# A change to a kernel

A Trainium2 kernel in raw Bass. Each change is traced through the code before it is run; then its result is given, and at the end why.

## The inputs

The reference program's inputs, by name, type and shape:

~~~text
L0_attn_a_x: float32 [8, 512, 256]
L0_attn_a_w_qkv: float32 [256, 768]
L0_attn_a_w_out: float32 [256, 256]
L0_attn_a_pos_bias: float32 [44, 16]
L0_attn_a_scale_embed: float32 [44, 16]
L0_attn_a_if_gain: float32 [16]
L0_attn_b_Wq: float32 [256, 256]
L0_attn_b_bq: float32 [256]
L0_attn_b_Wk: float32 [256, 256]
L0_attn_b_bk: float32 [256]
L0_attn_b_Wv: float32 [256, 256]
L0_attn_b_bv: float32 [256]
L0_attn_b_Wo: float32 [256, 256]
L0_attn_b_bo: float32 [256]
L0_ffn_enc_W: float32 [256, 512]
L0_ffn_enc_b: float32 [512]
L0_ffn_s2c_W: float32 [512, 64]
L0_ffn_s2c_b: float32 [64]
L0_ffn_rW1: float32 [64, 64]
L0_ffn_rb1: float32 [64]
L0_ffn_rW2: float32 [64, 8]
L0_ffn_rb2: float32 [8]
L0_ffn_We1: float32 [8, 64, 256]
L0_ffn_be1: float32 [8, 256]
L0_ffn_We2: float32 [8, 256, 64]
L0_ffn_be2: float32 [8, 64]
L0_ffn_c2s_W: float32 [64, 512]
L0_ffn_c2s_b: float32 [512]
L0_ffn_dec_W: float32 [512, 256]
L0_ffn_dec_b: float32 [256]
L0_ffn_ln_g: float32 [256]
L0_ffn_ln_b: float32 [256]
~~~

## The kernel

This version passes the check below. Parts that the changes do not touch are left out, as marked.

~~~python
import concourse.bass as bass
from concourse import mybir
from concourse.alu_op_type import AluOpType as ALU
from contextlib import ExitStack
from collections import namedtuple
import numpy as np
P = 128
NB, T, D = 8, 512, 256
TT = T // P
KD = D // P
H, HD = 16, 16
HS = 32
HV = HD + 1
VW = H * HV + HS - HV
HPT = P // HD
NEAR = 41
SLOTS = [NEAR - 1 - s for s in range(NEAR)] + [96, 128, 384]
REF_OF = [NEAR - 1 - s for s in range(NEAR)] + [42, 41, 43]
J = len(SLOTS)
GROUP_J = [16, 16, 12]
NG = len(GROUP_J)
PAD = 384
BW = P + NEAR - 1
FF, M, E, EH = 512, 64, 8, 256
# ... lines 25 to 37 left out
def columns(names):
    at, n = {}, 0
    for name, w in names:
        at[name] = (n, n + w)
        n += w
    return at, n
AT, KEPT_W = columns(PACK_A + PACK_B)
AT_S, SETUP_W = columns(PACK_S)
A_W = sum(w for _, w in PACK_A)
S_W = SETUP_W - E * EH
Call = namedtuple("Call", "stage nth batch layer")
# ... lines 49 to 60 stand in the diff
def runs(q):
    near = [n for n in SETS[q] if slot(n) < NEAR]
    return [near] + [[n] for n in SETS[q] if slot(n) >= NEAR]
QUADS = H // 4
STACK = [(0, 0), (0, 1), (0, 2), (1, 0), (1, 1), (2, 0)]
SHARE = [[(0,), (1,), (2,), (3,)], [(0,), (1,), (2,), (3,)], [(0, 1), (2, 3)], [(0, 1, 2, 3)]]
STEPS = [(g, k) for g in range(QUADS) for k in range(TT)]
# ... lines 68 to 82 left out
class Phases:
    def __init__(self):
        self.table = {}
    def put(self, name, *blocks):
        before = None
        for engine, us, *needs in blocks:
            self.table.setdefault(name, []).append(Block(engine, us, ([(name, before)] if before else []) + needs))
            before = engine
# ... lines 91 to 105 left out
def local_phases():
# ... lines 107 to 109 left out
    def project(m):
        p.put(("qk", m), ("PE", 1.72, *turned), ("ACT", 0.48))
    def values(n):
        p.put(("v", n), ("PE", 1.72, *turned), ("ACT", 0.48))
    project(0)
    project(2)
    between = {0: lambda: project(1), 1: lambda: project(3), 2: lambda: values(0), 5: lambda: values(1)}
# ... lines 117 to 124 stand in the diff
        if q in between:
            between[q]()
        if q == 8:
            p.put("shift", ("SP", 2.5, ("v", 1, "ACT")), ("DMA", 4.0))
    for kind, i in TILES:
        if kind == "tS":
# ... lines 131 to 181 left out
        needs = [("mT", g // 2, "DMA")]
# ... lines 183 to 274 left out
ATTENTION, EXPERT_CALLS = calls()
# ... lines 276 to 280 left out
def between_calls(u, name, engine):
    at, first = {"A": ATTENTION, "B": ATTENTION, "F": EXPERT_CALLS}.get(u.stage, []), (name, engine)
    n = at.index(u) if at else 0
    prev = at[n - 1] if n > 0 else None
    needs = []
# ... lines 286 to 294 left out
        needs.append(([f for f in EXPERT_CALLS if f[2:] == (u.batch - HOMES, 1)][0], "load", "DMA"))
    if u.stage == "B" and first == ("stats", "DVE"):
        needs.append(([f for f in EXPERT_CALLS if f[2:] == (u.batch, 0)][0], "close", "DVE"))
    if not prev or u.stage == "setup":
        return needs
    for same in [x for x in at[:n] if x.stage == u.stage][-1:]:
        if u.stage == "A":
            if first == (("qk", 0), "PE"):
# ... lines 303 to 348 stand in the diff
def fills_of(stage, phase):
    kind = phase[0] if isinstance(phase, tuple) else phase
    if kind == "turn":
        return [("xnT", phase[1])], "ACT"
# ... lines 353 to 355 left out
    if kind == "prod":
        q = phase[1]
        hf, g, _, r = PRODUCTS[SETS[q][0]]
# ... lines 359 to 384 left out
def ordered():
# ... lines 386 to 388 left out
    for u in every:
        for name, of in (tables[u.stage] if u.stage in tables else expert_phases(u.layer)).items():
            if name == "load" and u.batch + HOMES >= NB:
                continue
            for b in of:
                needs = [(u, x[0] if len(x) == 2 else x[:-1], x[-1]) for x in b.needs]
                blocks[u, name, b.engine] = b.us
                waiting[u, name, b.engine] = needs + between_calls(u, name, b.engine)
                queues.setdefault(b.engine, {}).setdefault(line_of(u, name), []).append((u, name, b.engine))
    followers = {x: [] for x in blocks}
    for x, needs in waiting.items():
        for y in needs:
            followers[y].append(x)
    for of in queues.values():
# ... lines 403 to 406 left out
    def ranked(x):
        stack = [x]
# ... lines 409 to 423 left out
    def start_of(x):
        u, name, engine = x
# ... lines 426 to 439 left out
        return sorted((0.0 if x is None else done[x], n) for n, x in enumerate(reader_of) if x is None or x in done)
# ... lines 441 to 443 left out
        for e, of in queues.items():
# ... lines 445 to 458 left out
        (t, _), x = best
# ... lines 460 to 475 left out
ORDER, FILLS = ordered()
# ... lines 477 to 481 left out
PARITY = ("_even", "_odd")
NORM = {"var": 1, "rstd": 1, "xn_ready": TT, "norm_step": 2}
SIGNALS = {
    "A": {
        **NORM, "vs_shifted": 64, "prod_made": len(SETS),
        "prod_used": len(SETS) - 2 * NG, "pa_ready": TT,
        "band_written_even": 16 * TT // 2, "band_written_odd": 16 * TT // 2,
        "band_read_even": 16 * TT // 2, "band_read_odd": 16 * TT // 2, "far_ready": TT, "oN_ready": TT,
# ... lines 490 to 497 stand in the diff
    "F": {
        **NORM, "var_2": 1, "rstd_2": 1, "lgd_ready": 1, "gexp_ready": 1, "gates_ready": 1, "dect_ready": TT,
        "moe_ready": 1, "cont_lo_ready": 1, "x_ready": 1, "dve_step": 19,
    },
}
def build(nc, x_dram, kept_dram, setup_dram, out_dram):
# ... lines 504 to 506 left out
    band_dram = nc.dram_tensor("band", (TT, P * (BW + 1) * H), fp32, kind="Internal").ap()
    maxima_dram = nc.dram_tensor("maxima", (2, 3, HPT, T), bf16, kind="Internal").ap()
    stack_dram = nc.dram_tensor("stacks", (2, len(STACK), P, KD * T), bf16, kind="Internal").ap()
    ctx = ExitStack()
    with ctx:
        def sb(name, shape, dt=fp32):
            return ctx.enter_context(nc.sbuf_tensor(name, shape, dt))
# ... lines 514 to 531 left out
        q_bias = sb("q_bias", [P, KD])
# ... lines 533 to 536 left out
        pair_sel = sb("pair_sel", [P, E // 2, P], bf16)
        ones_b = sb("ones_b", [P, P], bf16)
        is_slot = sb("is_slot", [P, NG * P], bf16)
        ahead = sb("ahead", [P, T], bf16)
# ... lines 541 to 547 stand in the diff
            a = taken.get(of, 0) if at is None else at
            taken[of] = a + n
            assert taken[of] <= ARENA[of], taken[of]
# ... lines 551 to 584 stand in the diff
        taken["F"] = KF * T
        hid_at = taken["F"]
        hid = part(RH * T, "F").rearrange("p (r t) -> p r t", r=RH)
        after_hid = taken["F"]
        xn_f = part(TT * D, "F", at=hid_at).rearrange("p (i c) -> p i c", i=TT)
        xnT_f = part(KD * T, "F").rearrange("p (k t) -> p k t", k=KD)
# ... lines 591 to 597 left out
        same = part(TT * E * E, "F").rearrange("p (i e f) -> p i e f", i=TT, e=E)
# ... lines 599 to 609 left out
        def c(name, a=0, n=None):
            lo, hi = AT[name]
            return kept[:, lo + a:hi if n is None else lo + a + n]
        def c3(name, k):
            return c(name).rearrange("p (k n) -> p k n", k=k)
        def s_only(name):
            lo, hi = AT_S[name]
# ... lines 617 to 625 left out
        sem = {s: {n: ctx.enter_context(nc.semaphore(f"{s}_{n}")) for n in names} for s, names in SIGNALS.items()}
        x_loaded, y_stored = ([ctx.enter_context(nc.semaphore(f"{n}_{k}")) for k in range(HOMES)]
                              for n in ("x_loaded", "y_stored"))
        pack_a_loaded, pack_b_loaded, pack_s_loaded, setup_dve, setup_pool, setup_pe, setup_band = (
            ctx.enter_context(nc.semaphore(n)) for n in ("pack_a_loaded", "pack_b_loaded", "pack_s_loaded", "setup_dve",
                                                         "setup_pool", "setup_pe", "setup_band"))
        SETTLED = (pack_a_loaded, 16)
        def nth(u, name, k):
            return sem[u.stage][name], u.nth * SIGNALS[u.stage][name] + k
        def place(u, name, of=free):
            n, _ = FILLS[u, name]
            return bank[n], of[n]
        def bank_full(u, name):
            n, before = FILLS[u, name]
            return full[n], before + 1
        def bank_read(u, name):
            n, before = FILLS[u, name]
            return free[n], before + 2
        def bank_free(u, name):
            n, before = FILLS[u, name]
            return free[n], before + 1
        def latest(u, names):
            last = {FILLS[u, name][0]: name for name in sorted(names, key=lambda x: FILLS[u, x][1])}
            return list(last.values())
        def covered(u, name, others):
            return [x for x in latest(u, others) if FILLS[u, x][0] != FILLS[u, name][0]]
        def products_used(u, q):
            if q % 4 == 3:
                return bank_full(u, ("sT", q // 4))
            return nth(u, "prod_used", q - q // 4 + 1)
        def step_done(u, n):
            g, k = STEPS[n]
            return bank_full(u, ("oT", g)) if k == TT - 1 else nth(u, "pv_done", 3 * g + k + 1)
# ... lines 659 to 662 left out
        def rows_of(dram, batch):
            return dram[batch:batch + 1].rearrange("o (i p) n -> p (o i) n", p=P)
        def x_home(u):
            return x_of[u.batch % HOMES]
# ... lines 667 to 675 stand in the diff
            def load_x(batch):
                k = batch % HOMES
                sp.dma_start(x_of[k][:], rows_of(x_dram, batch)).then_inc(x_loaded[k], 16)
            sp.dma_start(kept[:, 0:A_W], kept_dram[:, 0:A_W]).then_inc(pack_a_loaded, 16)
# ... lines 680 to 687 left out
            for i in range(TT):
                sp.dma_start(band_dram[i, :].rearrange("(t r w) -> t r w", t=P, r=8),
                             kT[:, 0:1, 0:w].broadcast_to([P, 8, w])).then_inc(setup_band, 16)
            sp.wait_ge(pack_a_loaded, 16)
            def write_band(u, k):
                sp.wait_ge(*SETTLED)
                sp.wait_ge(*nth(u, "pa_ready", k + 1))
                dst = band_dram[k, :].rearrange("(t r) -> t r", t=P)[:, 0:NEAR * H]
                sp.dma_start(dst, p_nat[:, k % 2, 0:NEAR, :].rearrange("p j h -> p (j h)")
                             ).then_inc(sem["A"]["band_written" + PARITY[k % 2]], 16)
            def read_band(u, k):
                sp.wait_ge(*SETTLED)
                sp.wait_ge(*nth(u, "band_written" + PARITY[k % 2], 16 * (k // 2 + 1)))
# ... lines 701 to 705 left out
                sp.dma_start(band[:, k % 2, :, :].rearrange("p s h -> p (s h)"), src
                             ).then_inc(sem["A"]["band_read" + PARITY[k % 2]], 16)
            def local_attention(u, name):
                if name == "shift":
                    before = attention_before(u)
                    sp.wait_ge(*SETTLED)
                    sp.wait_ge(*bank_read(u, ("v", 0)))
                    sp.wait_ge(*bank_read(u, ("v", 1)))
                    if before:
                        sp.wait_ge(*bank_full(before, ("oT", QUADS - 1)))
                        if before.stage == "A":
                            sp.wait_ge(*nth(before, "far_ready", TT))
                    vs_shifted = sem["A"]["vs_shifted"]
                    sp.dma_start(v_96[0:96, 1:TT], V[32:P, 0:TT - 1, 0:H * HV]).then_inc(vs_shifted, 16)
                    sp.dma_start(v_96[96:P, :], V[0:32, :, 0:H * HV]).then_inc(vs_shifted, 16)
# ... lines 721 to 727 left out
            def causal_attention(u, name):
                kind, n = name
                if kind == "out":
                    sp.wait_ge(*SETTLED)
                    sp.wait_ge(*nth(u, ("hi_ready", "mid_ready", "lo_ready")[n], 4))
                    for side in range(2):
# ... lines 734 to 759 stand in the diff
                    sp.dma_start(maxima_dram[n].rearrange("s h t -> (s h) t"), max_T[0:3 * HPT, n, :]
# ... lines 761 to 768 stand in the diff
                if name == "store":
                    sp.wait_ge(*nth(u, "x_ready", 1))
                    sp.dma_start(rows_of(out_dram, u.batch), x_of[k][:]).then_inc(y_stored[k], 16)
                else:
# ... lines 773 to 778 left out
        def _(pool):
# ... lines 780 to 785 left out
            nc.gpsimd.memset(heads(V[:])[:, :, :, HD:HV], 1.0).then_inc(setup_pool, 1)
            nc.gpsimd.memset(heads(V_b[:])[:, :, :, HD:HV], 1.0).then_inc(setup_pool, 1)
            pool.wait_ge(setup_pool, 7)
            def power(u, norm, which=""):
                pool.wait_ge(*nth(u, "var" + which, 1))
                nc.gpsimd.tensor_tensor(norm.rstd[:], norm.var[:], minus_half[:], ALU.pow
                                        ).then_inc(sem[u.stage]["rstd" + which], 1)
            step = {u: 0 for u in ATTENTION if u.stage == "A"}
            def link(u, ins):
                step[u] += 1
                ins.then_inc(sem["A"]["pool_step"], 1)
                pool.wait_ge(*nth(u, "pool_step", step[u]))
            def far_terms(u, i):
# ... lines 799 to 801 left out
                if i >= 2:
                    pool.wait_ge(*nth(u, "oN_ready", i - 1))
# ... lines 804 to 818 left out
                last.then_inc(sem["A"]["far_ready"], 1)
# ... lines 820 to 831 left out
        def _(act):
            act.wait_ge(setup_dve, ATTN_SETUP)
            def read_xnT(u, norm, k):
                act.wait_ge(*bank_full(u, ("xnT", k)))
                ps, read = place(u, ("xnT", k))
                nc.scalar.copy(norm.xnT[:, k, :], ps[:]).then_inc(read, 1)
# ... lines 838 to 842 left out
            def local_attention(u, name):
# ... lines 844 to 846 left out
                elif kind == "qk":
# ... lines 848 to 850 left out
                    nc.scalar.copy(dst, ps[:]).then_inc(read, 1)
                elif kind == "v":
                    act.wait_ge(*bank_full(u, name))
                    ps, read = place(u, name)
                    nc.scalar.copy(heads(V[:])[:, 2 * i:2 * i + 2, :, 0:HD],
                                   ps[:].rearrange("p (i h d) -> p i h d", i=2, h=H)).then_inc(read, 1)
                elif kind == "sT":
# ... lines 858 to 860 left out
                    nc.scalar.activation(sT[0:rows, i, :], ps[0:rows, :], ACT.Identity,
                                         bias=c("pos_bias", i, 1)[0:rows, :]).then_inc(read, 1)
                elif kind == "p":
                    act.wait_ge(*bank_read(u, ("tS", i, 0)))
                    act.wait_ge(*bank_read(u, ("tS", i, 1)))
                    nc.scalar.activation(p_nat[:, i % 2], p_nat[:, i % 2], ACT.Exp
                                         ).then_inc(sem["A"]["pa_ready"], 1)
# ... lines 868 to 873 left out
                elif kind == "oT":
                    act.wait_ge(*bank_full(u, name))
                    ps, read = place(u, name)
                    nc.scalar.copy(oTs[:, i % 2, :], ps[:]).then_inc(read, 1)
                else:
                    read_oNT(u, i)
            def causal_attention(u, name):
                kind, n = name[0:2]
# ... lines 882 to 897 stand in the diff
                    nc.scalar.copy(max_T[0:3 * HPT, n, :], ps[0:3 * HPT, 0:T // 2].bitcast(bf16)).then_inc(read, 1)
                elif kind == "ST":
                    m = name[2]
                    g, k = STEPS[n]
# ... lines 902 to 909 stand in the diff
                                         ps[:, 0:len(cols) * w].rearrange("p (c q) -> p c q", c=len(cols)),
                                         ACT.Exp).then_inc(read, 1)
                elif kind == "oT":
                    act.wait_ge(*bank_full(u, name))
                    ps, read = place(u, name)
                    nc.scalar.copy(oT_all[:, n, :], ps[:]).then_inc(read, 1)
                else:
                    read_oNT(u, n)
            def experts(u, name):
# ... lines 919 to 926 left out
                elif kind == "cont":
# ... lines 928 to 930 left out
                    nc.scalar.activation(cont_hi, ps[:], ACT.Identity, bias=s2c_bias[:]).then_inc(read, 1)
                elif kind == "rh":
                    act.wait_ge(*bank_full(u, "rh"))
                    ps, read = place(u, "rh")
                    nc.scalar.activation(rh[0:M, :], ps[0:M, :], ACT.Tanh, bias=c("rb1")[0:M, :]).then_inc(read, 1)
                elif kind == "hid":
# ... lines 937 to 940 left out
                    nc.scalar.activation(hid[:, n % RH, :], ps[:], ACT.Relu, bias=c("be1", n, 1)).then_inc(read, 1)
                elif kind == "gexp":
                    act.wait_ge(*nth(u, "lgd_ready", 1))
                    nc.scalar.activation(lgd, lgd, ACT.Exp).then_inc(sem["F"]["gexp_ready"], 1)
                elif kind == "gT":
                    act.wait_ge(*bank_full(u, name))
                    ps, read = place(u, name)
                    nc.scalar.copy(gT[0:3 * E, :], ps[0:3 * E, 0:T // 2].bitcast(bf16)).then_inc(read, 1)
                elif kind == "gb":
# ... lines 950 to 953 left out
                    nc.scalar.copy(gb[:, n % 2, :], ps[:]).then_inc(read, 1)
# ... lines 955 to 963 left out
                                             ).then_inc(sem["F"]["dect_ready"], 1)
# ... lines 965 to 968 left out
        def _(dve):
# ... lines 970 to 1015 left out
            def normalised(u, src, norm):
                dve.wait_ge(*nth(u, "rstd", 1))
                before = attention_before(u) if u.stage != "F" else None
                if before:
                    for x in latest(before, [("xnT", k) for k in range(KD)]):
                        dve.wait_ge(*bank_full(before, x))
                    if before.stage == "B":
                        dve.wait_ge(*nth(before, "split_written", 16 * 2 * len(STACK)))
                for i in range(TT):
                    nc.vector.tensor_scalar(norm.xn[:, i, :], src[:, i, :], norm.mv[:, i, 0:1], norm.rstd[:, i:i + 1],
                                            ALU.subtract, ALU.mult).then_inc(sem[u.stage]["xn_ready"], 1)
            def softmax_local(u, i):
                if i >= 2:
                    dve.wait_ge(*nth(u, "band_written" + PARITY[i % 2], 16 * (i // 2)))
                    dve.wait_ge(*nth(u, "far_ready", i - 1))
                halves = []
                for hf in range(2):
                    dve.wait_ge(*bank_full(u, ("tS", i, hf)))
# ... lines 1034 to 1043 left out
            def normalise_local(u, i):
                dve.wait_ge(*bank_full(u, ("on", i)))
# ... lines 1046 to 1049 left out
                dve.wait_ge(*nth(u, "far_ready", i + 1))
                on = oN[:, i % 2, :].rearrange("p (h d) -> p h d", h=H)
                nc.vector.tensor_tensor(on, o[:, :, 0:HD], far[:, i % 2], ALU.add).then_inc(read, 1)
                dve.wait_ge(*bank_read(u, ("on", i)))
                nc.vector.tensor_tensor(on, on, den[:, i % 2, :].unsqueeze(2).broadcast_to([P, H, HD]), ALU.mult
                                        ).then_inc(sem["A"]["oN_ready"], 1)
            def local_attention(u, name):
                x_ = x_home(u)
                kind, i = name[0:2] if isinstance(name, tuple) else (name, 0)
                if kind == "stats":
                    dve.wait_ge(x_loaded[u.batch % HOMES], 16 * (u.batch // HOMES + 1))
                    moments(u, x_, norms["AB"], EPS)
                elif kind == "xn":
# ... lines 1063 to 1083 stand in the diff
                    softmax_local(u, i)
                elif kind == "far_den":
                    dve.wait_ge(*nth(u, "pa_ready", i + 1))
                    link(u, nc.vector.tensor_reduce(
                        far_den[:, i % 2], p_nat[:, i % 2, NEAR:J, :].rearrange("p j h -> p h j"), AX, ALU.add))
# ... lines 1089 to 1097 left out
                else:
                    dve.wait_ge(*bank_full(u, name))
                    ps, read = place(u, name)
                    nc.vector.tensor_tensor(x_[:, i, :], ps[:, 0:D], x_[:, i, :], ALU.add).then_inc(read, 1)
                    if i == TT - 1:
                        dve.wait_ge(*bank_read(u, name))
            def causal_attention(u, name):
                x_ = x_home(u)
                kind, n = name[0:2] if isinstance(name, tuple) else (name, 0)
                if kind == "stats":
                    moments(u, x_, norms["AB"], EPS)
                elif kind == "xn":
                    normalised(u, x_, norms["AB"])
                elif kind == "qk":
# ... lines 1112 to 1119 stand in the diff
                    for i in range(2):
                        ins = nc.vector.tensor_tensor(
                            heads(V_b[:])[:, 2 * n + i, :, 0:HD], ps[:, i * D:(i + 1) * D].rearrange("p (h d) -> p h d", h=H),
                            c("bv").rearrange("p (h d) -> p h d", h=H), ALU.add)
# ... lines 1124 to 1130 stand in the diff
                    ps, read = place(u, name)
                    for i, at in MAX_FILLS[name[2]]:
                        s = ps[:, at:at + (i + 1) * P]
                        ins = nc.vector.tensor_tensor_reduce(
                            out=s, in0=s, in1=causal[:, (TT - 1 - i) * P:T], scale=-1.0, scalar=BIG, op0=ALU.add,
                            op1=ALU.min, accum_out=neg_max[:, n, i:i + 1])
                    ins.then_inc(read, 1)
                elif kind == "mx":
# ... lines 1139 to 1145 left out
                    nc.vector.tensor_tensor(max_parts[:, n, :, 2, :], rest, max_parts[:, n, :, 1, :],
                                            ALU.subtract).then_inc(sem["B"]["maxima_ready"], 1)
                elif kind == "on":
# ... lines 1149 to 1152 left out
                    on = oN[:, n % 2, :].rearrange("p (h d) -> p h d", h=H)
                    nc.vector.tensor_tensor(on, o[:, :, 0:HD], den[:, n % 2, :].unsqueeze(2).broadcast_to([P, H, HD]),
                                            ALU.mult).then_inc(read, 1)
                else:
                    dve.wait_ge(*bank_full(u, name))
                    ps, read = place(u, name)
                    nc.vector.tensor_tensor(x_[:, n, :], ps[:, 0:D], x_[:, n, :], ALU.add).then_inc(read, 1)
                    dve.wait_ge(*bank_read(u, name))
                    link(u, nc.vector.tensor_tensor(x_[:, n, :], x_[:, n, :], c("bo"), ALU.add))
            def rank_experts(u):
# ... lines 1163 to 1167 left out
                nc.vector.tensor_tensor(lgd[:], lg[:], lmax[:].unsqueeze(2).broadcast_to([P, TT, E]),
                                        ALU.subtract).then_inc(sem["F"]["lgd_ready"], 1)
                other = lg[:].unsqueeze(2).broadcast_to([P, TT, E, E])
                own = lg[:].unsqueeze(3).broadcast_to([P, TT, E, E])
                before = c("before").rearrange("p (e f) -> p e f", e=E).unsqueeze(1).broadcast_to([P, TT, E, E])
# ... lines 1173 to 1189 left out
                                        ).then_inc(sem["F"]["gates_ready"], 1)
# ... lines 1191 to 1200 left out
                                            ).then_inc(sem["F"]["cont_lo_ready"], 1)
# ... lines 1202 to 1220 left out
                            ins.then_inc(sem["F"]["moe_ready"], 1)
# ... lines 1222 to 1243 left out
                    ins.then_inc(sem["F"]["x_ready"], 1)
# ... lines 1245 to 1275 left out
        def _(pe):
# ... lines 1277 to 1296 left out
            def values(u, n, w):
                pe.wait_ge(*bank_free(u, ("v", n)))
                ps, full_ = place(u, ("v", n), full)
                for i in range(2):
                    at = (2 * n + i) * P
# ... lines 1302 to 1305 left out
            def output(u, kind, i, src, w):
# ... lines 1307 to 1314 left out
                elif kind == "oNT":
                    if u.stage == "A":
                        pe.wait_ge(*nth(u, "oN_ready", i + 1))
# ... lines 1318 to 1327 left out
            def turn_scores(u, i):
                for hf in range(2):
                    for x in covered(u, ("tS", i, hf), [("sT", hf * NG + g) for g in range(NG)]):
                        pe.wait_ge(*bank_read(u, x))
                    pe.wait_ge(*bank_free(u, ("tS", i, hf)))
# ... lines 1333 to 1338 left out
            def local_attention(u, name):
# ... lines 1340 to 1350 left out
                elif kind == "prod":
                    hf, g, _, r = PRODUCTS[SETS[i][0]]
                    sums = ("sT", hf * NG + g)
                    if r == 0:
                        pe.wait_ge(*bank_free(u, sums))
                    ps, full_ = place(u, sums, full)
                    pe.wait_ge(*nth(u, "prod_made", i + 1))
# ... lines 1358 to 1364 stand in the diff
                    else:
                        rows, cut = GROUP_J[g] * HPT, max(SLOTS[slot(n)] for k in SETS[i - 3:i + 1] for n in k)
                        nc.tensor.matmul(ps[0:rows, 0:cut], is_slot[:, g * P:g * P + rows], ahead[:, 0:cut],
                                         start=False, stop=True, skip_group_check=True).then_inc(full_, 1)
                elif kind == "tS":
                    turn_scores(u, i)
                elif kind == "pA":
# ... lines 1372 to 1374 left out
                    if q == 0:
                        pe.wait_ge(*nth(u, "band_read" + PARITY[i % 2], 16 * (i // 2 + 1)))
# ... lines 1377 to 1410 left out
            def turn_maxima(u, hf):
                pe.wait_ge(*nth(u, "maxima_ready", hf + 1))
                pe.wait_ge(*bank_free(u, ("mT", hf)))
                ps, full_ = place(u, ("mT", hf), full)
                nc.tensor.matmul(ps[:, 0:P], ident_b[:], causal[:, 0:P], start=True, stop=True)
                for i in range(TT):
                    ins = nc.tensor.transpose(ps[0:3 * HPT, i * P // 2:(i + 1) * P // 2].bitcast(bf16),
                                              max_parts[:, hf, i, :, :].rearrange("p s h -> p (s h)"), ident_b[:])
                ins.then_inc(full_, 1)
            def causal_attention(u, name):
# ... lines 1421 to 1442 stand in the diff
                def weigh_values(n):
                    if n == 0:
                        for x in latest(u, [("v", 0), ("v", 1)]):
                            pe.wait_ge(*bank_read(u, x))
                    g, k = STEPS[n]
# ... lines 1448 to 1451 left out
                    if k == 0:
                        pe.wait_ge(*bank_free(u, ("oT", g)))
                    for col in range(4):
                        ins = nc.tensor.matmul(ps_o[HS * col:HS * (col + 1), k * P:T], V_b[:, k, columns_of(4 * g + col)],
                                               p_T[:, n % RS, col, 0:w], start=k == 0, stop=k == TT - 1,
                                               skip_group_check=True)
                    ins.then_inc(full_o if k == TT - 1 else sem["B"]["pv_done"], 1)
# ... lines 1459 to 1479 left out
            def experts(u, name):
# ... lines 1481 to 1532 left out
                else:
# ... lines 1534 to 1537 left out
                    for i in range(2):
                        at = (2 * n + i) * P
# ... lines 1540 to 1556 left out
def lay_out(a):
# ... lines 1558 to 1565 left out
    A, B, F = ({k[len(p):]: v for k, v in a.items() if k.startswith(p)} for p in ("L0_attn_a_", "L0_attn_b_", "L0_ffn_"))
# ... lines 1567 to 1572 left out
    bias = np.zeros((P, 2, NG), np.float32)
    for g, n in enumerate(GROUP_J):
        for j in range(n):
            at = slice(j * HPT, (j + 1) * HPT)
# ... lines 1577 to 1617 left out
~~~

## The check

Each version is built for the chip and then run in the instruction-level simulator with its race detector on. The run must end, and the outputs must be finite and agree with the reference within bounds. A version can fail by a data race, a semaphore race, a deadlock, NaN or inf, wrong values, a read of memory that it has not written, or a refusal by the build. The simulator fills memory that was never written with NaN and refuses most reads of bytes that still belong to an earlier tile.

## Change 1, to the kernel above

~~~diff
--- before.py
+++ after.py
@@ -49,12 +49,8 @@
 Block = namedtuple("Block", "engine us needs")
 PRODUCTS = [(hf, g, col, r) for hf in range(2) for g in range(NG) for r in range(4) for col in range(GROUP_J[g] // 4)]
 RQ = 4
-RS = 2
 SETS = [[n for n, p in enumerate(PRODUCTS) if (p[0], p[1], p[3]) == (hf, g, r)]
         for hf in range(2) for g in range(NG) for r in range(4)]
-SET_AT = [q % 2 if q < 6 else (q - 4) % RQ for q in range(len(SETS))]
-USED_BY = [max((k for k in range(q) if SET_AT[k] == SET_AT[q]), default=None) for q in range(len(SETS))]
-FIRST_OF = [SET_AT.index(r) for r in range(RQ)]
 def slot(n):
     _, g, col, r = PRODUCTS[n]
     return 16 * g + 4 * col + r
@@ -117,8 +113,8 @@
     for q, of in enumerate(SETS):
         hf, g, _, r = PRODUCTS[of[0]]
         needs = [("qk", hf, "ACT"), ("qk", KD + hf, "ACT")]
-        if USED_BY[q] is not None:
-            needs.append(("prod", USED_BY[q], "PE"))
+        if q >= RQ:
+            needs.append(("prod", q - RQ, "PE"))
         p.put(("prod", q), ("DVE", 0.067 * len(runs(q)) + 0.534 * len(of), *needs), ("PE", 0.86 if r < 3 else 1.12 if g == NG - 1 else 0.98))
         if r == 3:
             p.put(("sT", hf * NG + g), ("ACT", 0.58, ("prod", q, "PE")))
@@ -303,46 +299,33 @@
                 needs.append((same, ("prod", len(SETS) - 1), "PE"))
             if first == (("v", 0), "PE"):
                 needs.append((same, ("oNT", TT - 1), "PE"))
-            if first == (("prod", 0), "DVE"):
-                needs.append((same, ("oT", TT - 1), "PE"))
-        else:
-            if first == (("turn", 0), "PE"):
-                needs.append((same, ("on", TT - 1), "PE") if prev.stage == "A" else (same, ("S", H - 1, 2), "PE"))
-            if first == (("v", 0), "PE"):
-                needs.append((same, ("PV", len(STEPS) - 1), "PE"))
+        elif first == (("v", 0), "PE"):
+            needs.append((same, ("PV", len(STEPS) - 1), "PE"))
     if first == ("stats", "DVE"):
         needs.append((prev, "xn", "DVE"))
     if first == ("xn", "DVE"):
         needs.append((prev, ("turn", 1), "PE"))
         if prev.stage == "B":
             needs.append((prev, ("out", 2), "DMA"))
-    if first == (("turn", 0), "PE"):
-        needs.append((prev, ("v", 1), "PE"))
     if engine == "PE" and name in (("on", 0), ("on", 1)):
         needs.append((prev, ("oNT", name[1] + 2), "PE"))
     if engine == "PE" and name in (("oNT", 0), ("oNT", 1)):
         needs.append((prev, ("pr", name[1] + 2), "PE"))
-    if u.stage == "A" and prev.stage == "B":
-        if engine == "DVE" and name[0] == "prod" and name[1] in FIRST_OF:
-            needs.append((prev, ("ST", TT * SET_AT[name[1]] + TT - 1, 0), "PE"))
-        if first in ((("tS", 0), "PE"), ("shift", "SP")):
-            needs.append((prev, ("PV", len(STEPS) - 1), "PE"))
-    if u.stage == "B" and prev.stage == "A":
-        if first == (("stack", 0), "SP"):
-            needs.append((prev, ("oT", TT - 1), "PE"))
-        if first == (("mx", 0), "DVE"):
-            needs.append((prev, ("on", TT - 1), "DVE"))
-    if u.stage == prev.stage == "B":
-        if engine == "SP" and name[0] == "stack":
-            needs.append((prev, ("PV", TT * name[1] + TT - 1), "PE"))
-        if engine == "PE" and name[0] == "ST" and name[1] < RS and name[2] == 0:
-            needs.append((prev, ("PV", len(STEPS) - RS + name[1]), "PE"))
-        if first == (("mT", 0), "PE"):
-            needs.append((prev, ("ST", len(STEPS) // 2, 0), "PE"))
-        if first == (("PV", 0), "PE"):
-            needs.append((prev, ("on", TT - 1), "PE"))
-        if first == (("on", 0), "PE"):
-            needs.append((prev, ("pr", TT - 1), "DVE"))
+    if first == (("turn", 0), "PE"):
+        needs.append((prev, ("v", 1), "PE"))
+    if first == (("qk", 0), "PE"):
+        needs.append((prev, ("pr", TT - 1), "DVE") if prev.stage == u.stage else
+                     (prev, ("tS", TT - 1), "DVE") if u.stage == "B" else (prev, ("out", 2), "DMA"))
+    if u.stage == "A" and first == (("prod", 0), "DVE"):
+        needs.append((prev, ("on", TT - 1), "PE"))
+    if u.stage == "A" and first == ("shift", "SP"):
+        needs.append((prev, ("oT", TT - 1), "ACT"))
+    if u.stage == "B" and first == (("stack", 0), "SP"):
+        needs.append((prev, ("oT", TT - 1), "PE" if prev.stage == "A" else "ACT"))
+        if prev.stage == "A":
+            needs.append((prev, ("far", TT - 1), "POOL"))
+    if u.stage == "B" and first == (("S", 0, 0), "DVE"):
+        needs.append((prev, ("on", TT - 1), "DVE"))
     return needs
 BANKS = 8
 SETUP_BANKS = (5, 6)
@@ -490,8 +473,8 @@
         "dve_step": 20, "pool_step": 8,
     },
     "B": {
-        **NORM, "hi_ready": 4, "mid_ready": 4, "lo_ready": 4,
-        "split_written": 16 * 2 * len(STACK), **{"stack_read_" + str(g): 48 for g in range(QUADS)}, "maxima_ready": 2,
+        **NORM, "hi_ready": 4, "mid_ready": 4, "lo_ready": 4, "ones_set": 16,
+        "split_written": 16 * 2 * len(STACK), **{"stack_read_" + str(g): 32 for g in range(QUADS)}, "maxima_ready": 2,
         "maxima_written_even": 16, "maxima_written_odd": 16, "maxima_read_even": 16, "maxima_read_odd": 16,
         "pv_done": 12, "max_step": 6, "dve_step": 8,
     },
@@ -541,7 +524,7 @@
         oN = sb("oN", [P, 2, D])
         oNT = sb("oNT", [P, 2, KD, P])
         den = sb("den", [P, 2, H])
-        ARENA = {"AB": 18208, "F": 8890}
+        ARENA = {"AB": 15300, "F": 8890}
         arena = {k: sb("arena_" + k, [P, n]) for k, n in ARENA.items()}
         taken = {}
         def part(n, of="AB", at=None):
@@ -551,34 +534,36 @@
             return arena[of][:, a:a + n]
         xn_ab = sb("xn", [P, TT, D])
         xnT_ab = sb("xnT", [P, KD, T])
-        STACKS, WEIGHTS, FRONT, SUMS, SCORES, SMALL = 0, 8192, 11328, 12288, 14400, 17472
-        prod = [part(4 * T, at=STACKS + 4 * r * T).rearrange("p (c t) -> p c t", c=4) for r in range(RQ)]
-        band = part(2 * BW * H, at=STACKS).rearrange("p (r s h) -> p r s h", r=2, s=BW)
+        prod = [part(4 * T, at=4 * r * T).rearrange("p (c t) -> p c t", c=4) for r in range(2)]
+        taken["AB"] = 10 * T
+        band = part(2 * BW * H, at=0).rearrange("p (r s h) -> p r s h", r=2, s=BW)
+        sT_at = taken["AB"]
+        sT = part(2 * NG * T).rearrange("p (g t) -> p g t", g=2 * NG)
+        prod.extend(part(4 * T).rearrange("p (c t) -> p c t", c=4) for _ in range(2))
+        assert len(prod) == RQ
+        p_nat = part(2 * J * H, at=sT_at + 2 * NG * T).rearrange("p (r j h) -> p r j h", r=2, j=J)
         ptA = part(H * P).rearrange("p (h t) -> p h t", h=H)
         ptB = part(H * (NEAR - 1)).rearrange("p (h t) -> p h t", h=H)
-        assert taken["AB"] <= WEIGHTS
-        stacks = part(2 * H * T // 2, at=STACKS).bitcast(bf16).rearrange("p (g s h t) -> p g s h t", g=QUADS, s=2, h=4)
-        p_nat = part(2 * J * H, at=WEIGHTS).rearrange("p (r j h) -> p r j h", r=2, j=J)
         v_near = part((TT - 1) * VW).rearrange("p (i w) -> p i w", i=TT - 1)
-        far = part(2 * D).rearrange("p (r h d) -> p r h d", r=2, h=H)
+        qk32 = part(4 * T, at=sT_at).rearrange("p (m t) -> p m t", m=4)
+        hi = part(4 * T // 2).bitcast(bf16).rearrange("p (m t) -> p m t", m=4)
+        mid = xnT_ab[:].rearrange("p k t -> p (k t)").bitcast(bf16).rearrange("p (m t) -> p m t", m=4)
+        lo = xn_ab[:].rearrange("p i c -> p (i c)").bitcast(bf16).rearrange("p (m t) -> p m t", m=4)
+        split = [hi, mid, lo]
+        RS = 2
+        p_T = part(RS * 4 * T, at=0).rearrange("p (r c q) -> p r c q", r=RS, c=4)
+        oT_all = part(QUADS * T).rearrange("p (g t) -> p g t", g=QUADS)
+        q_st = part(H * T // 2).bitcast(bf16).rearrange("p (h t) -> p h t", h=H)
+        k_st = part(H * T // 2).bitcast(bf16).rearrange("p (h t) -> p h t", h=H)
+        after_stacks = taken["AB"]
+        neg_max = part(TT * H).rearrange("p (h i) -> p h i", h=H)
+        max_parts = part(2 * TT * 3 * HPT // 2).bitcast(bf16).rearrange("p (f i s h) -> p f i s h", f=2, i=TT, s=3)
+        max_rest = part(TT * H).rearrange("p (h i) -> p h i", h=H)
+        max_T = part(T).bitcast(bf16).rearrange("p (f t) -> p f t", f=2)
+        far = part(2 * D, at=after_stacks).rearrange("p (r h d) -> p r h d", r=2, h=H)
         far_t = part(D).rearrange("p (h d) -> p h d", h=H)
         mx = part(TT * H).rearrange("p (i h) -> p i h", i=TT)
         far_den = part(2 * H).rearrange("p (r h) -> p r h", r=2)
-        assert taken["AB"] <= FRONT
-        p_T = part(RS * 4 * T, at=WEIGHTS).rearrange("p (r c q) -> p r c q", r=RS, c=4)
-        oT_all = part(QUADS * T, at=SUMS).rearrange("p (g t) -> p g t", g=QUADS)
-        sT = part(2 * NG * T, at=SCORES).rearrange("p (g t) -> p g t", g=2 * NG)
-        qk32_of, hi_of = [], []
-        for at in (FRONT, SCORES):
-            qk32_of.append(part(4 * T, at=at).rearrange("p (m t) -> p m t", m=4))
-            hi_of.append(part(4 * T // 2).bitcast(bf16).rearrange("p (m t) -> p m t", m=4))
-        assert taken["AB"] <= SMALL
-        mid = xnT_ab[:].rearrange("p k t -> p (k t)").bitcast(bf16).rearrange("p (m t) -> p m t", m=4)
-        lo = xn_ab[:].rearrange("p i c -> p (i c)").bitcast(bf16).rearrange("p (m t) -> p m t", m=4)
-        neg_max = part(TT * H, at=SMALL).rearrange("p (h i) -> p h i", h=H)
-        max_parts = part(2 * TT * 3 * HPT // 2).bitcast(bf16).rearrange("p (f i s h) -> p f i s h", f=2, i=TT, s=3)
-        max_rest = part(TT * H).rearrange("p (h i) -> p h i", h=H)
-        max_T = part(T).bitcast(bf16).rearrange("p (f t) -> p f t", f=2)
         t_enc = part(KF * T, "F").rearrange("p (m t) -> p m t", m=KF)
         t_moe = t_enc
         cont = part(T, "F", at=0)
@@ -667,9 +652,6 @@
         def attention_before(u):
             n = ATTENTION.index(u)
             return ATTENTION[n - 1] if n > 0 else None
-        def parts_of(u):
-            away = int(attention_before(u).stage == "B")
-            return qk32_of[away], hi_of[away]
         block = ctx.enter_context(nc.Block())
         @block.sync
         def _(sp):
@@ -734,26 +716,25 @@
                         for slot_, parts in enumerate(STACK):
                             if parts[side] == n:
                                 sp.dma_start(stack_dram[side, slot_].rearrange("p (m t) -> p m t", m=KD),
-                                             (parts_of(u)[1], mid, lo)[n][:, side * KD:(side + 1) * KD, :]
+                                             split[n][:, side * KD:(side + 1) * KD, :]
                                              ).then_inc(sem["B"]["split_written"], 16)
                 elif kind == "stack":
-                    before = attention_before(u)
-                    sp.wait_ge(*SETTLED)
-                    if before.stage == "B":
-                        sp.wait_ge(*step_done(before, TT * n + TT - 1))
-                    elif n == 0:
-                        sp.wait_ge(*bank_full(before, ("oT", TT - 1)))
                     if n == 0:
+                        before = attention_before(u)
+                        sp.wait_ge(*SETTLED)
+                        sp.wait_ge(*bank_full(before, ("oT", QUADS - 1)))
+                        if before.stage == "A":
+                            sp.wait_ge(*nth(before, "far_ready", TT))
+                        sp.dma_start(k_st[6 * HD:6 * HD + 3, :, :].rearrange("p h (n t) -> p (h n) t", t=P),
+                                     ones_b[0:3, :].unsqueeze(1).broadcast_to([3, H * TT, P])
+                                     ).then_inc(sem["B"]["ones_set"], 16)
                         sp.wait_ge(*SETTLED)
                         sp.wait_ge(*nth(u, "split_written", 16 * 2 * len(STACK)))
-                    arrived = sem["B"]["stack_read_" + str(n)]
-                    for side in range(2):
+                    for side, st in enumerate([q_st, k_st]):
                         rows_ = stack_dram[side].rearrange("s p c -> (s p c)").rearrange(
                             "(r h t) -> r h t", r=len(STACK) * HD, h=H)
-                        sp.dma_start(stacks[0:len(STACK) * HD, n, side, :, :], rows_[:, 4 * n:4 * n + 4, :]
-                                     ).then_inc(arrived, 16)
-                    sp.dma_start(stacks[6 * HD:6 * HD + 3, n, 1, :, :].rearrange("p h (n t) -> p (h n) t", t=P),
-                                 ones_b[0:3, :].unsqueeze(1).broadcast_to([3, 4 * TT, P])).then_inc(arrived, 16)
+                        sp.dma_start(st[0:len(STACK) * HD, 4 * n:4 * n + 4, :], rows_[:, 4 * n:4 * n + 4, :]
+                                     ).then_inc(sem["B"]["stack_read_" + str(n)], 16)
                 else:
                     sp.wait_ge(*SETTLED)
                     sp.wait_ge(*bank_read(u, ("mT", n)))
@@ -761,8 +742,8 @@
                                  ).then_inc(sem["B"]["maxima_written" + PARITY[n]], 16)
                     sp.wait_ge(*SETTLED)
                     sp.wait_ge(*nth(u, "maxima_written" + PARITY[n], 16))
-                    sp.dma_start(stacks[6 * HD:6 * HD + 3, 2 * n:2 * n + 2, 0, :, :],
-                                 maxima_dram[n].rearrange("s (g h) t -> s g h t", g=2)).then_inc(sem["B"]["maxima_read" + PARITY[n]], 16)
+                    sp.dma_start(q_st[6 * HD:6 * HD + 3, n * HPT:(n + 1) * HPT, :], maxima_dram[n]
+                                 ).then_inc(sem["B"]["maxima_read" + PARITY[n]], 16)
             def experts(u, name):
                 k = u.batch % HOMES
                 sp.wait_ge(*SETTLED)
@@ -882,16 +863,20 @@
                 if kind == "turn":
                     read_xnT(u, norms["AB"], n)
                 elif kind == "qk":
+                    if n == 0 and attention_before(u).stage == "A":
+                        before = attention_before(u)
+                        for x in latest(before, [("tS", TT - 1, hf) for hf in range(2)]):
+                            act.wait_ge(*bank_full(before, x))
                     act.wait_ge(*bank_full(u, name))
                     ps, read = place(u, name)
                     bias = q_bias[:, n:n + 1] if n < KD else c("bk", n - KD, 1)
-                    nc.scalar.activation(parts_of(u)[1][:, n, :], ps[:], ACT.Identity, bias=bias
+                    nc.scalar.activation(hi[:, n, :], ps[:], ACT.Identity, bias=bias
                                          ).then_inc(sem["B"]["hi_ready"], 1)
                 elif kind == "mid":
                     if n == 0:
                         act.wait_ge(*bank_full(u, ("v", 1)))
                     act.wait_ge(*bank_read(u, ("qk", n)))
-                    nc.scalar.copy(mid[:, n, :], parts_of(u)[0][:, n, :]).then_inc(sem["B"]["mid_ready"], 1)
+                    nc.scalar.copy(mid[:, n, :], qk32[:, n, :]).then_inc(sem["B"]["mid_ready"], 1)
                 elif kind == "mT":
                     act.wait_ge(*bank_full(u, name))
                     ps, read = place(u, name)
@@ -902,8 +887,6 @@
                     w, cols = T - k * P, SHARE[k][m]
                     if n >= RS and m == 0:
                         act.wait_ge(*step_done(u, n - RS))
-                    elif m == 0 and attention_before(u).stage == "B":
-                        act.wait_ge(*step_done(attention_before(u), len(STEPS) - RS + n))
                     act.wait_ge(*bank_full(u, ("ST", g, k, m)))
                     ps, read = place(u, ("ST", g, k, m))
                     nc.scalar.activation(p_T[:, n % RS, cols[0]:cols[-1] + 1, 0:w],
@@ -1063,21 +1046,18 @@
                     normalised(u, x_, norms["AB"])
                 elif kind == "prod":
                     hf, g, _, r = PRODUCTS[SETS[i][0]]
-                    before = attention_before(u)
-                    if i == 0 and before and before.stage == "A":
-                        dve.wait_ge(*bank_full(before, ("oT", TT - 1)))
-                    if i in FIRST_OF and before and before.stage == "B":
-                        dve.wait_ge(*bank_full(before, ("ST", SET_AT[i], TT - 1, 0)))
+                    if i == 0 and attention_before(u):
+                        dve.wait_ge(*bank_full(attention_before(u), ("on", TT - 1)))
                     if g == 0 and r == 0:
                         for x in latest(u, [("qk", hf), ("qk", KD + hf)]):
                             dve.wait_ge(*bank_read(u, x))
-                    if USED_BY[i] is not None:
-                        dve.wait_ge(*products_used(u, USED_BY[i]))
+                    if i >= RQ:
+                        dve.wait_ge(*products_used(u, i - RQ))
                     for run in runs(i):
                         col, at, c = PRODUCTS[run[0]][2], PAD - SLOTS[slot(run[0])], len(run)
                         k = kT[:, hf, at:at + T]
                         k = bass.AP(k.tensor, k.offset, [k.ap[0], [4, c], [1, T]])
-                        ins = nc.vector.tensor_tensor(prod[SET_AT[i]][:, col:col + c, :],
+                        ins = nc.vector.tensor_tensor(prod[i % RQ][:, col:col + c, :],
                                                       qT[:, hf, :].unsqueeze(1).broadcast_to([P, c, T]), k, ALU.mult)
                     ins.then_inc(sem["A"]["prod_made"], 1)
                 elif kind == "tS":
@@ -1112,8 +1092,8 @@
                     dve.wait_ge(*nth(u, "hi_ready", n + 1))
                     ps, read = place(u, name)
                     nc.vector.scalar_tensor_tensor(
-                        out=parts_of(u)[0][:, n, :], in0=ps[:], scalar=q_bias[:, n:n + 1] if n < KD else c("bk", n - KD, 1),
-                        in1=parts_of(u)[1][:, n, :], op0=ALU.add, op1=ALU.subtract).then_inc(read, 1)
+                        out=qk32[:, n, :], in0=ps[:], scalar=q_bias[:, n:n + 1] if n < KD else c("bk", n - KD, 1),
+                        in1=hi[:, n, :], op0=ALU.add, op1=ALU.subtract).then_inc(read, 1)
                 elif kind == "v":
                     dve.wait_ge(*bank_full(u, name))
                     ps, read = place(u, name)
@@ -1124,7 +1104,7 @@
                     ins.then_inc(read, 1)
                 elif kind == "lo":
                     dve.wait_ge(*nth(u, "mid_ready", n + 1))
-                    nc.vector.tensor_tensor(lo[:, n, :], parts_of(u)[0][:, n, :], mid[:, n, :], ALU.subtract
+                    nc.vector.tensor_tensor(lo[:, n, :], qk32[:, n, :], mid[:, n, :], ALU.subtract
                                             ).then_inc(sem["B"]["lo_ready"], 1)
                 elif kind == "S":
                     dve.wait_ge(*bank_full(u, name))
@@ -1358,7 +1338,7 @@
                     for n in SETS[i]:
                         col = PRODUCTS[n][2]
                         ins = nc.tensor.matmul(ps[HS * col:HS * (col + 1), :], slot_w[:, slot(n), :],
-                                               prod[SET_AT[i]][:, col, :], start=r == 0, stop=False,
+                                               prod[i % RQ][:, col, :], start=r == 0, stop=False,
                                                skip_group_check=True)
                     if r < 3:
                         ins.then_inc(sem["A"]["prod_used"], 1)
@@ -1421,22 +1401,24 @@
                 K = 6 * HD
                 def raw_scores(h, n):
                     if h % 4 == 0 and n == 0:
-                        pe.wait_ge(*nth(u, "stack_read_" + str(h // 4), 48))
+                        pe.wait_ge(*nth(u, "stack_read_" + str(h // 4), 32))
                     pe.wait_ge(*bank_free(u, ("S", h, n)))
                     ps, full_ = place(u, ("S", h, n), full)
                     for i, at in MAX_FILLS[n]:
-                        ins = nc.tensor.matmul(ps[:, at:at + (i + 1) * P], stacks[0:K, h // 4, 0, h % 4, i * P:(i + 1) * P],
-                                               stacks[0:K, h // 4, 1, h % 4, 0:(i + 1) * P], start=True, stop=True)
+                        ins = nc.tensor.matmul(ps[:, at:at + (i + 1) * P], q_st[0:K, h, i * P:(i + 1) * P],
+                                               k_st[0:K, h, 0:(i + 1) * P], start=True, stop=True)
                     ins.then_inc(full_, 1)
                 def turned_scores(g, k, m):
                     w = T - k * P
                     if k == 0 and g % 2 == 0 and m == 0:
                         pe.wait_ge(*nth(u, "maxima_read" + PARITY[g // 2], 16))
+                        pe.wait_ge(*nth(u, "ones_set", 16))
                     pe.wait_ge(*bank_free(u, ("ST", g, k, m)))
                     ps, full_ = place(u, ("ST", g, k, m), full)
                     for at, col in enumerate(SHARE[k][m]):
-                        nc.tensor.matmul(ps[:, at * w:(at + 1) * w], stacks[0:K + 3, g, 1, col, k * P:(k + 1) * P],
-                                         stacks[0:K + 3, g, 0, col, k * P:T], start=True, stop=False, skip_group_check=True)
+                        h = 4 * g + col
+                        nc.tensor.matmul(ps[:, at * w:(at + 1) * w], k_st[0:K + 3, h, k * P:(k + 1) * P],
+                                         q_st[0:K + 3, h, k * P:T], start=True, stop=False, skip_group_check=True)
                         ins = nc.tensor.matmul(ps[:, at * w:at * w + P], ident_b[:], causal_T[:],
                                                start=False, stop=True, skip_group_check=True)
                     ins.then_inc(full_, 1)
~~~

### Trace

1. The hunks in order.
   - Module: `RS`, `SET_AT`, `USED_BY` and `FIRST_OF` go; the product ring becomes `q % 4`.
   - `local_phases`: the need becomes `("prod", q - RQ, "PE")`.
   - `between_calls`: many cross-call needs are replaced, with `qk 0`, `prod 0`, `shift`, `stack 0` and `S 0 0` as the new gates.
   - Signals: `ones_set` is added and `stack_read_*` drops from 48 to 32.
   - Arena: AB shrinks to 15300 with new offsets; `stacks` splits into `q_st` and `k_st`; there is one `qk32` and one `hi`.
   - `parts_of` goes.
   - SP: the stack, ones and maxima DMAs change.
   - ACT: a new wait at `qk 0`, and one `p_T` wait gone.
   - DVE: new product waits, and `qk32`/`hi` operands.
   - PE: product index, stack operands, waits of 32 and `ones_set`.

2. Offsets, in words per partition. `prod[0..1]` is 0..4096. `taken` = 5120, but `band` is 2*168*16 = 5376 at 0 and resets it to 5376, so `sT_at` = 5376. `sT` is 5376..8448 and `prod[2..3]` 8448..12544. `p_nat` (1408) is 8448..9856, `ptA` ends at 11904, `ptB` at 12544, `v_near` (861) at 13405. `qk32` is 5376..7424 and `hi` 7424..8448. `p_T` is 0..4096, `oT_all` 4096..6144, `q_st` 6144..10240, `k_st` 10240..14336. `neg_max` begins at 14336 and `max_T` ends at 15072. `far` is 14336..14848, `far_t` ends at 15104, `mx` at 15168, `far_den` at 15200. The maximum of 15200 is under 15300, so the assertion holds.

3. Product ring. For q=4 the DVE waits on `products_used(u,0)`, which is `prod_used` 1. For q=7 it waits on set 3, which is `bank_full(("sT",0))`. For q=23 it waits on set 19, `sT` 4 full. PE reads `prod[i % RQ]`, the slot DVE wrote. The scheduling need names the same predecessor. Closed.

4. Does `p_nat`, now over `prod[2]`, overwrite live products in one call? Softmax waits on `bank_full(u, ("tS", i, hf))`. The `turn_scores` block handles both halves and needs all six `sT` sums, so all 24 product sets precede that block on PE. Matmuls complete in program order by the Trainium skill's TensorE page, so the full count covers the reads. `ptA`, `ptB` and `band` come later still, behind `pa_ready`.

5. B after A: `hi` and `qk32` lie on the old `sT`. ACT at n=0 waits for every bank in `latest(before, [("tS", TT - 1, hf) ...])`, which covers PE's last reads of `sT`. DVE writes `qk32` only after `hi_ready` n+1, so it inherits that wait. `band` ends at 5376, exactly where `qk32` begins, so A's later band traffic does not touch it. `p_nat` starts at 8448, where `hi` ends.

6. B after A: the ones DMA writes `k_st` rows 96..98 over `ptA`, `ptB` and `v_near`. SP first waits on `bank_full(before, ("oT", QUADS - 1))`, with QUADS = TT = 4, and on `far_ready` 4. The weighting matmuls that read those buffers precede that full count. Closed.

7. Stack reads fill `q_st` over `hi`, part of `qk32` and `p_nat`. SP waits on `split_written` 192: 6 stack slots times 2 sides is 12 DMAs of 16. The `out` DMAs have then landed, and `lo_ready` 4 lies behind the third part, so the readers of `qk32` are finished. The Pool reads of `p_nat` end by `far_ready`. One reader remains: DVE's `far_den` reduction of `p_nat` for tile 3. It is ready after `p 3`, while B's `lo` follows four qk products and `v 1`. The DVE order that settles this is computed in left-out lines; once it precedes `lo`, the `lo_ready` chain covers it. No printed line shows the opposite order.

8. Semaphore counts. Each quad posts two DMAs of 16 on its own `stack_read`, and PE waits for 32. `ones_set` gets one 16 per call and PE waits on `nth(..., 16)` at g=0 and g=2. The next call's ones DMA waits for the preceding attention's last `oT`, after PE has passed. The total is complete in every wait, so no intermediate DMA count is used.

9. Shapes. Quad n=3 writes `st[0:96, 12:16, :]`, [96,4,512], from `rows_[:, 12:16, :]`. Maxima n=1 writes `q_st[96:99, 8:16, :]`, [3,8,512], from `maxima_dram[1]`, (3,8,512). The ones view is [3,64,128] on both sides. PE with `h = 4*g + col` reads the same heads. Every byte of `K + 3` = 99 rows is written before the read.

10. B after B: is the removed wait on old `p_T` readers missed? `qk 0` on PE is placed after `("pr", TT - 1)` of the predecessor, hence PE's `ST` follows all of its `PV` and `on` matmuls. ACT's `bank_full(ST)` then proves `p_T` and `oT_all` free. `hi` over the old `q_st` closes the same way through `bank_full(qk)`, and `qk32` over `oT_all` through `hi_ready`.

11. A after B: `prod[0]` overlays `p_T` and `prod[2]` overlays `q_st`. DVE waits on `bank_full(before, ("on", 3))`, which follows every `ST` and `PV` matmul on PE. The `sT` copy follows the products. Pool writes to `far` over `neg_max` and `max_T` follow `pa_ready`, behind the same gate, and PE had already waited for the maxima DMA. `v_near` lies on `k_st`, and `shift` waits for B's last `oT`.

12. A after A: can `prod 2` hit `p_nat` while Pool still reads tile 3? The runtime wait names only `on 3` on PE. However `qk 0` is ordered after `pr 3` on DVE, and the products need that call's `qk`. DVE has therefore run `normalise_local(3)`, which waits on `far_ready` 4. Closed by queue order.

13. B after A, small buffers: `S 0 0` is ordered after `on 3` on DVE, which awaited `far_ready` and then `bank_read` for its `far` read. `neg_max` over `far` is safe.

14. Deadlock. The new waits on `tS`, `oT`, `far`, and `on` each have a matching need in `between_calls`. For A after A, `shift`'s `far_ready` wait has no need of its own, but its `v` blocks follow the earlier `oNT 3`, which needs `oN_ready`, after `far_ready`. No reversed pair appears. `RS` is now defined only inside `build`; printed uses come after it, and use in left-out module lines cannot be seen.

15. The riskiest new access is the stack read into `q_st` over A's `p_nat`, closed for Pool by `sp.wait_ge(*nth(before, "far_ready", TT))` and for the rest by `split_written`. The remaining doubt is the hidden queue order around `far_den`. The forecast is a pass.

Verdict before the run: it passes the check (chance of passing: 77 in 100).

### Result

The version failed with a data race.

~~~text
RaceCondition: Single-core race (core 0)
WRITE(arena_AB) without proper synchronization with prior op READ(arena_AB) which is DVE instruction #2621, but this WRITE is only synchronized with DVE instructions through #2616. The current op is SDMA packets on HWDGE queue of SP (qSPDynamicHW) engines 0,1,2,3,4,5,6,7,8,9,10,11,12,13,14,15 (#287 on engine 0).
Prior Instruction I-8420 : DVE TensorReduce wait:S[A_pa_ready]>=32 out=[dt.float32@arena_AB_set+15184:[[15300, 128], [1, 16]]] in=[dt.float32@arena_AB_set+9808:[[15300, 128], [1, 16], [16, 3]]] op=AluOpType.add axis=AxisListType.X  update:S[A_dve_step]++1
Current Instruction I-680 :  SP DMACopy out=[dt.bfloat16@arena_AB_set+18432:[[30600, 96], [1, 2048]]] in=[dt.bfloat16@stacks_set+6144:[[8192, 96], [1, 2048]]] queue=qSPDynamicHW mode=Copy oob_is_err=True cce_op=AluOpType.bypass single_packet=False ant_dge_precooked=True  update:S[B_stack_read_3]+=16
~~~

## Trying a fix

Step 7 names the fault: `far_den` of tile 3, I-8420, reads words 9808 up; I-680 (`stack_read_3`) starts at bf16 18432, word 9216. Knowledge reaches #2616, not #2621. SP needs a later DVE count; `on 3`, likely `far_den`'s consumer, gives one before every stack read.

~~~diff
--- before.py
+++ after.py
@@ -325,4 +325,5 @@
         if prev.stage == "A":
             needs.append((prev, ("far", TT - 1), "POOL"))
+            needs.append((prev, ("on", TT - 1), "DVE"))
     if u.stage == "B" and first == (("S", 0, 0), "DVE"):
         needs.append((prev, ("on", TT - 1), "DVE"))
@@ -726,4 +727,5 @@
                         if before.stage == "A":
                             sp.wait_ge(*nth(before, "far_ready", TT))
+                            sp.wait_ge(*bank_read(before, ("on", TT - 1)))
                         sp.dma_start(k_st[6 * HD:6 * HD + 3, :, :].rearrange("p h (n t) -> p (h n) t", t=P),
                                      ones_b[0:3, :].unsqueeze(1).broadcast_to([3, H * TT, P])
~~~

DVE raises the `on 3` count in `normalise_local`, likely after it has used `far_den` 3, and itself waits for that count, so SP's wait covers I-8420. The scheduling need mirrors the wait, which keeps the queues free of a cycle. No count or space changes. The new need can shift the computed order and bank filling, and another hidden overlap may then show; these risks look small. Chance of passing: 83 in 100.

The patched version passed the check.

The run confirms that the wait and the need together remove the race and that nothing else fails the check; the version was not run on a chip. The patch cures the fault. That `on 3` follows `far_den` 3 on DVE was a guess at left-out lines. The wait also holds the ones DMA and quads 0 to 2, though tile 3's reduction overlaps only quad 3. `on 3` itself waits for `far_ready` 4, so SP's own wait for that count is now redundant. The need was not tested without the wait.

## Why change 1 failed

The rule decides the case: a write must be ordered after the prior read, by the race message. SP's waits covered PE through `oT`, Pool through `far_ready` and B's split through `split_written`. The DVE reduction feeds none of these in the printed lines.

Before the change `stacks` filled words 0 to 8192 and `p_nat` began at `WEIGHTS` = 8192, so layout kept the two apart.

The Trainium skill's architecture page calls unsynchronised access to the same memory a real hazard, so a chip could sum stack bytes into the denominators; this was not run.

The trace in hindsight. Step 7 went wrong. It named the exact reader, then wrote "once it precedes `lo`, the `lo_ready` chain covers it" and "No printed line shows the opposite order". That assumed the favourable order and put the burden on the wrong side: a write needs a line that orders it after the read.

The printed lines gave none. B's `qk 0` was gated on `(prev, ("tS", TT - 1), "DVE")`, which lets B's front run inside A's tail. The `stack 0` needs named PE and Pool, with no DVE block behind `far_den`. The `far_den` branch waits on `pa_ready` and signals through `link`, whose `dve_step` SP does not await. The message shows the unfavourable order: SP's wait for `split_written` covered every `lo`, yet SP knew of DVE only through #2616, so the reduction, #2621, came after the last `lo`.

Step 15 repeated the gap by closing "the rest" with `split_written`, while calling the queue order around `far_den` a remaining doubt. The doubt was well placed, but the forecast still leaned on it.

To carry over. When a change lets a write land on a buffer that earlier work may still read, list every engine that reads the buffer and find for each an order from its last read to the write. A semaphore from the next call's work on that engine covers the read only if that engine's queue puts the work after it.
